# A change to a kernel

A Trainium2 kernel in Tile for eight cores. Each change is traced through the code before it is run; then its result is given, and at the end why.

## The inputs

From the reference program:

~~~python
kernel_name = 'mk_decoder_postln_d1_seqx_r8_51a411'
~~~

The reference program's inputs, by name, type and shape, before any split over the cores:

~~~text
x: bfloat16 [4, 256, 256]
ctx_512: bfloat16 [4, 256, 64]
L0_attn_Wq: bfloat16 [256, 256]
L0_attn_Wk: bfloat16 [256, 64]
L0_attn_Wv: bfloat16 [256, 64]
L0_attn_Wo: bfloat16 [256, 256]
L0_xattn_W0: bfloat16 [8, 64, 32]
L0_xattn_a_self0: bfloat16 [8, 32]
L0_xattn_a_neigh0: bfloat16 [8, 32]
L0_xattn_b0: bfloat16 [8, 32]
L0_xattn_W1: bfloat16 [8, 256, 32]
L0_xattn_a_self1: bfloat16 [8, 32]
L0_xattn_a_neigh1: bfloat16 [8, 32]
L0_xattn_b1: bfloat16 [8, 32]
L0_ffn_gate_w: bfloat16 [256, 8]
L0_ffn_gate_b: bfloat16 [8]
L0_ffn_w1: bfloat16 [8, 256, 1024]
L0_ffn_b1: bfloat16 [8, 1024]
L0_ffn_w2: bfloat16 [8, 1024, 256]
L0_ffn_b2: bfloat16 [8, 256]
~~~

## The kernel

This version passes the check below. Parts that the changes do not touch are left out, as marked.

~~~python
import numpy as np
import concourse.bass as bass
from concourse import mybir
from concourse.kernels.custom_comms.operand import DstId, remote_transfer
from concourse.libnrt import PhysicalAddress, get_dma_mask_from_physical, logical_to_physical_core_id
BF = mybir.dt.bfloat16
F32 = mybir.dt.float32
F32R = mybir.dt.float32r
U32 = mybir.dt.uint32
I32 = mybir.dt.int32
ACT = mybir.ActivationFunctionType
ALU = mybir.AluOpType
AX = mybir.AxisListType
ENG = mybir.EngineType
G8 = [list(range(8))]
ISQ = float(1.0 / np.sqrt(np.float32(8.0)))
def input_shard_spec():
    return {
        "x": (("core_a", "core_b"), None, None),
        "ctx_512": (("core_a", "core_b"), None, None),
    }
def _tables():
# ... lines 23 to 32 left out
    heads = ((row // 8)[:, None] == (row // 8)[None, :]).astype(np.float32)
    grp = ((row[:, None] // 4) == np.arange(8)[None, :]).astype(np.float32)
    rep = ((row[:, None] % 4) == np.arange(4)[None, :]).astype(np.float32)
    hmask = np.concatenate([((row // 32)[:, None] + 4 * kb == np.arange(8)[None, :]) for kb in range(2)], 1).astype(np.float32)
    misc = np.concatenate([maskj, iota, heads, grp, rep, hmask], 1)
    causal, bias = [], []
    for r in range(2):
        causal.append((row[:, None] <= (2 * np.arange(64) + r)[None, :]).astype(np.float32))
        bias.append(np.where(np.arange(256)[None, :] <= (2 * row + r)[:, None], 0.0, -1.0e30).astype(np.float32))
    sel = np.zeros((16, 8, 128), np.float32)
    for h in range(8):
        sel[8 + h, h] = 1.0
    c = np.ascontiguousarray
    return c(rope), c(misc), c(np.stack(causal)), c(np.stack(bias)), sel.reshape(16, 1024)
def _route(arm, rank, sender=None):
    def phys_of(r):
        return logical_to_physical_core_id(arm.logical - arm.logical % 8 + r, arm.node_id_4, trn_type="TRN2")
    phys = phys_of(rank)
    mask = get_dma_mask_from_physical(arm.pa.phys if sender is None else phys_of(sender), phys)
    pa = PhysicalAddress.from_phys(phys)
    return DstId(rid=pa.rid, pnc=pa.pnc), [e for e in range(16) if mask >> e & 1]
def _mask(engines):
    return sum(1 << e for e in engines)
def kernel(tc, ins, outs):
    nc = tc.nc
# ... lines 58 to 64 left out
    with (
        tc.tile_pool(name="sb", bufs=1) as sb,
        tc.tile_pool(name="wk", bufs=3) as wk,
        tc.tile_pool(name="ps_sc", bufs=4, space=bass.MemoryType.PSUM) as ps_sc,
        tc.tile_pool(name="ps_mm", bufs=2, space=bass.MemoryType.PSUM) as ps_mm,
        tc.tile_pool(name="ps_pv", bufs=2, space=bass.MemoryType.PSUM) as ps_pv,
        tc.manual_schedule(),
    ):
        def sct(name):
            return ps_sc.tile([128, 512], F32, name=name, tag="sc")
        def mmt(name):
            return ps_mm.tile([128, 512], F32, name=name, tag="mm")
        def pvt(name):
            return ps_pv.tile([128, 512], F32, name=name, tag="pv")
        wz = sb.tile([128, 512], BF, name="wz")
        nc.vector.memset(wz[:], 0.0)
        identf = sb.tile([128, 128], F32, name="identf")
        nc.gpsimd.memset(identf[:], 0.0)
        nc.gpsimd.affine_select(out=identf[:], in_=identf[:], compare_op=ALU.not_equal, fill=1.0, base=0, pattern=[[-1, 128]], channel_multiplier=1)
        ident = sb.tile([128, 128], BF, name="ident")
        nc.gpsimd.tensor_copy(ident[:], identf[:])
        def busy(dst, n, w=512):
            for _ in range(n):
                nc.tensor.matmul(dst[:, 0:w], lhsT=wz[:, 0:128], rhs=wz[:, 0:w], start=True, stop=True)
        busy(pvt("warm"), 7)
        x_sb = sb.tile([128, 2, 256], BF, name="x_sb")
        nc.sync.dma_start(out=x_sb[:], in_=ins["x"][0].rearrange("(t p) d -> p t d", p=128))
        wkk = sb.tile([128, 2, 64], BF, name="wkk")
        nc.scalar.dma_start(out=wkk[:], in_=ins["L0_attn_Wk"].rearrange("(k p) n -> p k n", p=128))
        wq = sb.tile([128, 2, 256], BF, name="wq")
        nc.scalar.dma_start(out=wq[:], in_=ins["L0_attn_Wq"].rearrange("(k p) n -> p k n", p=128))
        rope = sb.tile([128, 2, 256], F32, name="rope")
        nc.sync.dma_start(out=rope[:], in_=rope_t[:, :].rearrange("p (s n) -> p s n", s=2))
        misc = sb.tile([128, misc_np.shape[1]], F32, name="misc")
        nc.scalar.dma_start(out=misc[:], in_=misc_t[:, :])
        maskj = misc[:, 0:4]
        iota8 = misc[:, 4:12]
        heads = misc[:, 12:140]
        grp8 = misc[0:32, 140:148]
        rep4 = misc[0:32, 148:152]
        hmask = misc[:, 152:168].rearrange("p (b h) -> p b h", b=2)
        wv = sb.tile([128, 2, 64], BF, name="wv")
        nc.scalar.dma_start(out=wv[:], in_=ins["L0_attn_Wv"].rearrange("(k p) n -> p k n", p=128))
        pe_par = nc.tensor.snap(nc.tensor.partition_id() % 2)
        dve_par = nc.vector.snap(nc.vector.partition_id() % 2)
        sp_par = nc.sync.snap(nc.sync.partition_id() % 2)
        pool_par = nc.gpsimd.snap(nc.gpsimd.partition_id() % 2)
        pool_opar = nc.gpsimd.snap(1 - pool_par)
        cmask = sb.tile([128, 64], F32, name="cmask")
        nc.sync.dma_start(out=cmask[:], in_=causal_t[bass.ds(sp_par, 1), :, :].rearrange("a p f -> (a p) f"))
        ctx = sb.tile([128, 2, 64], BF, name="ctx")
        nc.sync.dma_start(out=ctx[:], in_=ins["ctx_512"][0].rearrange("(i two) d -> i two d", two=2))
        w0 = sb.tile([64, 8, 32], BF, name="w0")
        nc.sync.dma_start(out=w0[:], in_=ins["L0_xattn_W0"].rearrange("h f o -> f h o"))
        def bload(key, rows, n, eng=nc.sync):
            t = sb.tile([rows, n], BF, name="bc_" + key)
            ap = ins[key][:]
            if len(ins[key].shape) == 2:
                ap = ap.rearrange("h o -> (h o)")
            eng.dma_start(out=t[:], in_=ap.rearrange("(a n) -> a n", a=1).broadcast_to([rows, n]))
            return t
        arow = sb.tile([8, 128], BF, name="arow")
        for i, key in enumerate(("a_self0", "a_neigh0", "a_self1", "a_neigh1")):
            nc.sync.dma_start(out=arow[2 * i:2 * i + 2, :], in_=ins["L0_xattn_" + key].rearrange("(b h) o -> b (h o)", b=2))
        b0r = bload("L0_xattn_b0", 1, 256, nc.gpsimd)
        selr = sb.tile([128, 8, 128], F32R, name="selr")
        nc.vector.memset(selr[:].bitcast(F32), 0.0)
        t0 = sb.tile([128, 384], F32R, name="t0")
        t1o = sb.tile([128, 128], F32R, name="t1o")
        t1n = sb.tile([128, 128], F32R, name="t1n")
        for t in (t0, t1o, t1n):
            nc.vector.memset(t[:].bitcast(F32), 0.0)
        nc.gpsimd.dma_start(out=selr[0:16].bitcast(F32), in_=sel_t[:, :].rearrange("k (h n) -> k h n", h=8))
        fw1 = sb.tile([128, 8, 2, 1024], BF, name="fw1")
        fw2 = sb.tile([128, 8, 8, 256], BF, name="fw2")
        def wload(e):
            nc.sync.dma_start(out=fw1[:, e], in_=ins["L0_ffn_w1"][e].rearrange("(k p) f -> p k f", p=128))
            nc.sync.dma_start(out=fw2[:, e], in_=ins["L0_ffn_w2"][e].rearrange("(b p) d -> p b d", p=128))
        wload(0)
        wo = sb.tile([64, 4, 256], BF, name="wo")
# ... lines 145 to 147 left out
        xq = sb.tile([128, 256], BF, name="xq")
        nc.sync.dma_start(out=xq[:], in_=ins["x"][0].rearrange("(i two) d -> i two d", two=2)[:, bass.ds(sp_par, 1), :])
        w1g = sb.tile([128, 2, 8, 32], BF, name="w1g")
        for k in range(2):
            nc.sync.dma_start(out=w1g[:, k], in_=ins["L0_xattn_W1"][:, 128 * k:128 * k + 128, :].rearrange("h f o -> f h o"))
        cbias = sb.tile([128, 256], F32, name="cbias")
        nc.sync.dma_start(out=cbias[:], in_=bias_t[bass.ds(sp_par, 1), :, :].rearrange("a p f -> (a p) f"))
        b1r = bload("L0_xattn_b1", 1, 256)
        for e in range(1, 5):
            wload(e)
        gb = bload("L0_ffn_gate_b", 128, 8)
        gw = sb.tile([128, 2, 8], BF, name="gw")
        nc.sync.dma_start(out=gw[:], in_=ins["L0_ffn_gate_w"].rearrange("(k p) e -> p k e", p=128))
        fb1 = sb.tile([64, 128], BF, name="fb1")
        nc.sync.dma_start(out=fb1[:], in_=ins["L0_ffn_b1"].rearrange("e (b p) -> (e b) p", p=128))
        fb2 = sb.tile([8, 256], BF, name="fb2")
        nc.sync.dma_start(out=fb2[:], in_=ins["L0_ffn_b2"][:, :])
        nc.scalar.preload_act_table_set("natural_log_exp_and_others")
        vpad = sb.tile([128, 2, 8 * 144], F32R, name="vpad", tag="vpad")
# ... lines 167 to 169 left out
        eps_t = sb.tile([128, 1], F32, name="eps_t")
        nc.gpsimd.memset(eps_t[:], 1e-5)
        lnbig = sb.tile([128, 1], F32, name="lnbig")
        nc.gpsimd.memset(lnbig[:], float(np.log(1e10)))
        ones_r = sb.tile([1, 128], BF, name="ones_r")
        nc.gpsimd.memset(ones_r[:], 1.0)
        ones_c = sb.tile([128, 1], F32, name="ones_c")
        nc.gpsimd.memset(ones_c[:], 1.0)
        identr = sb.tile([128, 128], F32R, name="identr")
        nc.gpsimd.tensor_copy(identr[:], identf[:])
        wkr = sb.tile([128, 2, 2, 256], BF, name="wkr")
        wk_src = wkk[:].rearrange("p k (g d) -> p (k g) d", g=8)[:, :, None, :].broadcast_to([128, 16, 4, 8])
        wk_src2 = wkk[:].rearrange("p k (g n two) -> p (k g) n two", g=8, two=2)
        nc.vector.tensor_copy(wkr[:, 0].rearrange("p k (g r d) -> p (k g) r d", g=8, r=4), wk_src)
        wk_dst = wkr[:, 1].rearrange("p k (g r n two) -> p (k g) r n two", g=8, r=4, two=2)
        for i in range(2):
            nc.vector.tensor_copy(wk_dst[:, :, :, :, i], wk_src2[:, :, None, :, 1 - i].broadcast_to([128, 16, 4, 4]))
        wqs = sb.tile([128, 2, 256], BF, name="wqs")
        wq_p = wq[:].rearrange("p k (n two) -> p (k n) two", two=2)
        wqs_p = wqs[:].rearrange("p k (n two) -> p (k n) two", two=2)
        for i in range(2):
            nc.scalar.copy(wqs_p[:, :, i], wq_p[:, :, 1 - i])
        xT = sb.tile([128, 2, 256], BF, name="xT")
        for k in range(2):
            tp = ps_mm.tile([128, 256], BF, name="tp", tag="mm")
            for t in range(2):
                nc.tensor.transpose(tp[:, 128 * t:128 * t + 128], x_sb[:, t, 128 * k:128 * k + 128], ident[:])
            nc.vector.tensor_copy(xT[:, k, :], tp[:])
        xTo = xT[:].rearrange("p k (i two) -> p k two i", two=2)
        rope_own = rope[:].rearrange("p s (i two) -> p s two i", two=2)
        kT = sb.tile([128, 2, 256], F32R, name="kT")
        qr = sb.tile([128, 2, 128], F32, name="qr")
        qbd = sb.tile([128, 2, 4, 128], F32R, name="qbd", tag="qbd")
        kps, qps = [], []
        def proj(b):
            kp = mmt("kp") if b == 0 else pvt("kp")
            qp = mmt("qp") if b == 0 else pvt("qp")
            kps.append(kp)
            qps.append(qp)
            for i in range(2):
                for k in range(2):
                    nc.tensor.matmul(kp[:, 256 * i:256 * i + 256], lhsT=wkr[:, i, k, 128 * b:128 * b + 128], rhs=xT[:, k, :], start=(k == 0), stop=(k == 1))
            for i, w in ((0, wq), (1, wqs)):
                for k in range(2):
                    nc.tensor.matmul(qp[:, 128 * i:128 * i + 128], lhsT=w[:, k, 128 * b:128 * b + 128], rhs=xTo[:, k, bass.ds(pe_par, 1), :], start=(k == 0), stop=(k == 1))
        def rotate(b):
            kt = wk.tile([128, 2, 256], F32, name="kt", bufs=2)
            nc.vector.tensor_tensor(kt[:].rearrange("p s n -> p (s n)"), kps[b][:], rope[:].rearrange("p s n -> p (s n)"), op=ALU.mult)
            nc.gpsimd.tensor_tensor(kT[:, b, :], kt[:, 0, :], kt[:, 1, :], op=ALU.add)
            qt = wk.tile([128, 2, 128], F32, name="qt", bufs=2)
            nc.vector.tensor_tensor(qt[:].rearrange("p s (a n) -> p s a n", a=1), qps[b][:, 0:256].rearrange("p (s a n) -> p s a n", s=2, a=1), rope_own[:, :, bass.ds(dve_par, 1), :], op=ALU.mult)
            nc.vector.tensor_tensor(qr[:, b], qt[:, 0, :], qt[:, 1, :], op=ALU.add)
            for j in range(4):
                if j < 2 or (b == 1 and j < 3):
                    nc.vector.tensor_scalar(qbd[:, b, j, :], qr[:, b], maskj[:, j:j + 1], None, op0=ALU.mult)
                elif b == 0:
                    nc.scalar.activation(qbd[:, b, j, :], qr[:, b], ACT.Copy, scale=maskj[:, j:j + 1])
                else:
                    nc.gpsimd.tensor_scalar(qbd[:, b, j, :], qr[:, b], maskj[:, j:j + 1], None, op0=ALU.mult)
        proj(0)
        proj(1)
        vp = qps[1]
        for t in range(2):
            for k in range(2):
                nc.tensor.matmul(vp[:, 256 + 64 * t:320 + 64 * t], lhsT=xT[:, k, 128 * t:128 * t + 128], rhs=wv[:, k, :], start=(k == 0), stop=(k == 1))
        rotate(0)
        cm4 = cmask[:, None, :].broadcast_to([128, 4, 64])
        def qk(b, t, gi):
            sc = sct("sc")
            rows = slice(32 * gi, 32 * gi + 32)
            if t == 0:
                nc.tensor.matmul(sc[:], lhsT=kT[rows, b, 0:128], rhs=qbd[rows, b].rearrange("p j q -> p (j q)"), start=True, stop=True, tile_position=(32 * gi, 0))
            else:
                nc.tensor.matmul(sc[:, 0:256].rearrange("p (j q) -> p j q", j=4), lhsT=kT[rows, b, 128:256], rhs=qbd[rows, b, :, 64:128], start=True, stop=True, tile_position=(32 * gi, 0))
            return sc
        def expo(t, sc):
            w = 128 if t == 0 else 64
            pt = wk.tile([128, 4, w], F32R, name=f"pt{t}", tag=f"pt{t}", bufs=6)
            nc.scalar.activation(pt[:], sc[:, 0:4 * w].rearrange("p (j q) -> p j q", j=4), ACT.Exp, scale=ISQ)
            return pt
        def mask(pt, eng=nc.vector):
            eng.tensor_tensor(pt[:, :, 0:64], pt[:, :, 0:64].bitcast(F32), cm4, op=ALU.mult)
        def pv_acc(b, t, gi, pt):
            g = 4 * b + gi
            lhs = vpad[:, t, 136 * g:136 * g + 128]
            lo = pvs[0][:, 0:256].rearrange("p (j q) -> p j q", j=4)
            hi = pvs[1][:, 0:256].rearrange("p (j q) -> p j q", j=4)
            if t == 0:
                nc.tensor.matmul(lo, lhsT=lhs, rhs=pt[:, :, 0:64], start=(g == 0), stop=(g == 7))
                nc.tensor.matmul(hi, lhsT=lhs, rhs=pt[:, :, 64:128], start=(g == 0), stop=False)
            else:
                nc.tensor.matmul(hi, lhsT=lhs, rhs=pt[:], start=False, stop=(g == 7))
        oT = sb.tile([64, 4, 128], F32R, name="oT")
        def normalise(half):
            src = pvs[half]
            lns = wk.tile([64, 256], F32, name="lns", tag="pt1", bufs=6)
            nc.scalar.activation(lns[:], src[64:128, 0:256], ACT.Ln)
            rs = wk.tile([64, 256], F32, name="rs", tag="pt1", bufs=6)
            nc.scalar.activation(rs[:], lns[:], ACT.Exp, scale=-1.0)
            yield
            nc.vector.tensor_tensor(oT[:, :, 64 * half:64 * half + 64], src[0:64, 0:256].rearrange("p (j q) -> p j q", j=4), rs[:].rearrange("p (j q) -> p j q", j=4), op=ALU.mult)
        tiles = [(b, t, gi) for b, t in ((0, 0), (1, 0), (0, 1), (1, 1)) for gi in range(4)]
        busy(mmt("busy"), 4)
        scs = [qk(*tiles[i]) for i in range(4)]
        pts = [expo(0, sc) for sc in scs]
        prep = ps_mm.tile([128, 392], BF, name="prep", tag="mm")
        for r in range(2):
            nc.tensor.transpose(prep[0:64, 136 + 128 * r:264 + 128 * r], ctx[:, r, :], ident[:])
        for b in range(2):
            nc.tensor.transpose(prep[:, 64 * b:64 * b + 64], w0[:].rearrange("p h o -> p (h o)")[:, 128 * b:128 * b + 128], ident[0:64, 0:64])
        nc.tensor.transpose(prep[:, 128:136], arow[:], ident[0:8, 0:8])
        busy(mmt("busy"), 5)
        rotate(1)
        for t in range(2):
            nc.vector.tensor_copy(vdiag[:, t, :, 0:8], vp[:, 256 + 64 * t:320 + 64 * t].rearrange("p (g d) -> p g d", g=8))
        pvs = [pvt("pva"), pvt("pvb")]
        wor = sb.tile([64, 4, 256], F32R, name="wor")
        for i in range(4):
            mask(pts[i], nc.gpsimd if i == 3 else nc.vector)
        w0T = sb.tile([128, 128], BF, name="w0T")
        av = sb.tile([128, 2, 2, 2, 8], BF, name="av")
        wsn0 = sb.tile([64, 16], F32R, name="wsn0")
        cT = sb.tile([64, 2, 128], BF, name="cT")
        cTr = sb.tile([64, 2, 128], F32R, name="cTr")
        kmx = sb.tile([128, 2], F32, name="kmx")
        qmx = sb.tile([128, 2], F32, name="qmx")
        okf = sb.tile([128, 2], F32, name="okf")
        oki = sb.tile([1, 1], I32, name="oki")
        def bound(stage):
            if stage == 0:
                nc.vector.tensor_reduce(qmx[:], qr[:], axis=AX.X, op=ALU.max, apply_absolute_value=True)
                nc.vector.tensor_reduce(kmx[:], kT[:].bitcast(F32), axis=AX.X, op=ALU.max, apply_absolute_value=True)
                nc.vector.tensor_tensor(qmx[:], qmx[:], kmx[:], op=ALU.mult)
            elif stage == 1:
                bdp = mmt("bdp")
                nc.tensor.matmul(bdp[:, 0:2], lhsT=heads, rhs=qmx[:], start=True, stop=True)
                nc.vector.tensor_scalar(okf[:], bdp[:, 0:2], float(np.float32(60.0 / ISQ)), None, op0=ALU.is_le)
            else:
                okp = mmt("okp")
                nc.tensor.matmul(okp[0:1, 0:2], lhsT=ones_c[:], rhs=okf[:], start=True, stop=True)
                nc.vector.tensor_reduce(oki[:], okp[0:1, 0:2], axis=AX.X, op=ALU.min)
        def spread_s(bank, b, s):
            nc.tensor.matmul(bank[:].rearrange("p (h n) -> p h n", h=2), lhsT=s, rhs=identr[:, 2 * b:2 * b + 2, None].broadcast_to([128, 2, 256]), start=True, stop=False, skip_group_check=True)
        def spread_t(bank, b, t, c0, w):
            for i in range(2):
                nc.tensor.matmul(bank[:, 256 * i + c0:256 * i + c0 + w], lhsT=selr[:, 2 * b + i, :], rhs=t, start=False, stop=False, skip_group_check=True)
        def bend(A, bank, b, c0, c1, eng):
            src = bank[:].rearrange("p (h n) -> p h n", h=2)[:, :, c0:c1]
            if eng is nc.scalar:
                nc.scalar.activation(A[:, 2 * b:2 * b + 2, c0:c1], src, ACT.Relu, scale=-0.8)
            else:
                nc.vector.tensor_scalar(A[:, 2 * b:2 * b + 2, c0:c1], src, 0.0, -0.8, op0=ALU.min, op1=ALU.mult)
        def addback(A, bank, b, c0, c1):
            dst = bank[:].rearrange("p (h n) -> p h n", h=2)[:, :, c0:c1]
            nc.tensor.matmul(dst, lhsT=identr[:], rhs=A[:, 2 * b:2 * b + 2, c0:c1], start=False, stop=False, skip_group_check=True)
        A0 = sb.tile([128, 8, 256], F32R, name="A0", tag="A")
        feat0 = sb.tile([128, 2, 8, 66], BF, name="feat0")
        nc.gpsimd.memset(feat0[:, :, :, 32:33], 1.0)
        nc.gpsimd.memset(feat0[:, :, :, 65:66], 0.0)
        fs0 = sb.tile([128, 2, 8, 32], F32, name="fs0")
        for i in range(4, 22, 2):
            pair = (i, i + 1)
            if i < 16:
                scs = [qk(*tiles[k]) for k in pair]
                pts += [expo(tiles[i][1], sc) for sc in scs]
            if i == 8:
                fp = mmt("fp")
                for r in range(2):
                    nc.tensor.matmul(fp[:, 256 * r:256 * r + 256], lhsT=cT[:, r, :], rhs=w0[:].rearrange("p h o -> p (h o)"), start=True, stop=False)
                    nc.tensor.matmul(fp[:, 256 * r:256 * r + 256], lhsT=ones_r[:], rhs=b0r[:], start=False, stop=True)
            if i == 10:
                wsp = mmt("wsp")
                for b in range(2):
                    nc.tensor.matmul(wsp[0:64, 0:16].rearrange("p (s h) -> p s h", s=2), lhsT=w0T[:, 64 * b:64 * b + 64], rhs=av[:, 0, :, b, :], start=(b == 0), stop=(b == 1))
                nc.vector.tensor_copy(wsn0[:], wsp[0:64, 0:16])
            if i == 12:
                bound(1)
            if i == 14:
                stp = mmt("stp")
                nc.tensor.matmul(stp[0:16, 0:256], lhsT=wsn0[:], rhs=cTr[:].rearrange("p r n -> p (r n)"), start=True, stop=True)
                nc.tensor.matmul(stp[0:16, 256:384].rearrange("p (a n) -> p a n", a=1), lhsT=wsn0[:], rhs=cTr[:, bass.ds(pe_par, 1), :], start=True, stop=True)
            if i == 16:
                w1Tp = ps_sc.tile([128, 2, 256], BF, name="w1Tp", tag="sc")
                for b in range(2):
                    for k in range(2):
                        nc.tensor.transpose(w1Tp[:, b, 128 * k:128 * k + 128], w1g[:, k].rearrange("p h o -> p (h o)")[:, 128 * b:128 * b + 128], ident[:])
                bound(2)
            if i >= 6:
                for k in pair:
                    pv_acc(*tiles[k - 6], pts[k - 6])
            if i < 16:
                for k in pair:
                    mask(pts[k], nc.gpsimd if k in (5, 7, 9, 11, 13) else nc.vector)
            if i == 4:
                nc.vector.tensor_copy(cT[:].rearrange("p r n -> p (r n)"), prep[0:64, 136:392])
                nc.gpsimd.tensor_copy(cTr[:], cT[:])
                nc.vector.tensor_copy(w0T[:], prep[:, 0:128])
                for l in range(2):
                    nc.vector.tensor_tensor(av[:, l], prep[:, 128 + 4 * l:132 + 4 * l].rearrange("p (s b) -> p s b", s=2)[:, :, :, None].broadcast_to([128, 2, 2, 8]), hmask[:, None].broadcast_to([128, 2, 2, 8]), op=ALU.mult)
            if i == 6:
                bound(0)
            if i == 14:
                nc.vector.tensor_copy(t0[0:16], stp[0:16, 0:384])
                nc.gpsimd.tensor_copy(wor[:], wo[:])
                nc.scalar.copy(fs0[:].rearrange("p r h o -> p (r h o)"), fp[:])
            if i == 16:
                okv = nc.values_load(oki[0:1, 0:1], engines=[ENG.PE, ENG.Activation, ENG.DVE], min_val=0, max_val=128)
                norm0, norm1 = normalise(0), normalise(1)
                next(norm0)
                next(norm0, None)
        next(norm1)
        banks0 = {}
        w1T = sb.tile([128, 2, 256], BF, name="w1T")
        def spread0(b):
            banks0[b] = sct("tb")
            spread_s(banks0[b], b, t0[:, 256:384])
            spread_t(banks0[b], b, t0[:, 0:256], 0, 256)
        spread0(0)
        spread0(1)
        bend(A0, banks0[0], 0, 0, 256, nc.vector)
        bend(A0, banks0[1], 1, 0, 256, nc.scalar)
        next(norm1, None)
        nc.scalar.copy(w1T[:], w1Tp[:])
        w1r = sb.tile([128, 2, 272], F32R, name="w1r")
        nc.gpsimd.tensor_copy(w1r[:, :, 0:256], w1g[:].rearrange("p k h o -> p k (h o)"))
        wide = tc.alloc_semaphore("wide")
        with tc.If(okv < 128):
            fs = [wk.tile([128, 2, 256], F32, name="fs", tag="pt0", bufs=6) for _ in range(2)]
            ft = fs[0][:].rearrange("p a n -> p (a n)").rearrange("p (j q) -> p j q", j=4)
            sel32 = [wk.tile([32, 4, 128], F32R, name="sel32", tag="pt0", bufs=6) for _ in range(2)]
            mx = sb.tile([128, 32], F32, name="mx")
            mbd = wk.tile([32, 4, 128], F32R, name="mbd", tag="pt0", bufs=6)
            fe = wk.tile([128, 4, 128], F32R, name="fe", tag="pt0", bufs=6)
            fl = wk.tile([64, 256], F32, name="fl", tag="pt1", bufs=6)
            fp0, fp1 = mmt("fp0"), mmt("fp1")
            finished = {}
            with tc.tile_critical(name="wide", done=finished):
                count = [0]
                def step(eng, ops):
                    if count[0]:
                        eng.wait_ge(wide, count[0])
                    for what, a, kw in ops:
                        last = getattr(eng, what)(*a, **kw)
                    last.then_inc(wide, 1)
                    count[0] += 1
                def op(what, *a, **kw):
                    return (what, a, kw)
                V, S, T = nc.vector, nc.scalar, nc.tensor
                step(V, [op("tensor_copy", sel32[c][:], grp8[:, 4 * c:4 * c + 4, None].broadcast_to([32, 4, 128])) for c in range(2)])
                for g in range(8):
                    rows = slice(32 * (g % 4), 32 * (g % 4) + 32)
                    step(T, [
                        op("matmul", (fp0, fp1)[j // 2][:, 256 * (j % 2):256 * (j % 2) + 256], lhsT=qbd[rows, g // 4, j, :], rhs=kT[rows, g // 4, :], start=(j % 2 == 0), stop=True, tile_position=(32 * (g % 4), 0), skip_group_check=True)
                        for j in range(4)
                    ])
                    for c, fp in enumerate((fp0, fp1)):
                        step(V, [op("tensor_tensor", fs[c][:], fp[:].rearrange("p (j n) -> p j n", j=2), cbias[:, None, :].broadcast_to([128, 2, 256]), op=ALU.add)])
                    step(V, [op("tensor_reduce", mx[:, 4 * g + 2 * c:4 * g + 2 * c + 2], fs[c][:], axis=AX.X, op=ALU.max) for c in range(2)])
                step(T, [op("transpose", fp0[0:32, 0:128], mx[:], identf[:])])
                step(V, [op("scalar_tensor_tensor", mbd[:], fp0[0:32, None, 0:128].broadcast_to([32, 4, 128]), -1.0, rep4[:, :, None].broadcast_to([32, 4, 128]), op0=ALU.mult, op1=ALU.mult)])
                for t in range(2):
                    q0, w = 64 * t, 128 - 64 * t
                    for g in range(8):
                        b, rows = g // 4, slice(32 * (g % 4), 32 * (g % 4) + 32)
                        sc = fp1[:, 0:4 * w].rearrange("p (j q) -> p j q", j=4)
                        step(T, [op("matmul", sc, lhsT=sel32[g // 4][:, g % 4, :], rhs=mbd[:, :, q0:128], start=True, stop=False)])
                        step(T, [op("matmul", sc, lhsT=kT[rows, b, 128 * t:128 * t + 128], rhs=qbd[rows, b, :, q0:128], start=False, stop=True, tile_position=(32 * (g % 4), 0))])
                        step(V, [op("tensor_scalar", ft[:, :, 0:w], sc, 0.0, None, op0=ALU.min)])
                        step(S, [op("activation", fe[:, :, 0:w], ft[:, :, 0:w], ACT.Exp, scale=ISQ)])
                        step(V, [op("tensor_tensor", fe[:, :, 0:64], fe[:, :, 0:64].bitcast(F32), cm4, op=ALU.mult)])
                        lhs = vpad[:, t, 136 * g:136 * g + 128]
                        hi = pvs[1][:, 0:256].rearrange("p (j q) -> p j q", j=4)
                        if t == 0:
                            step(T, [
                                op("matmul", pvs[0][:, 0:256].rearrange("p (j q) -> p j q", j=4), lhsT=lhs, rhs=fe[:, :, 0:64], start=(g == 0), stop=(g == 7)),
                                op("matmul", hi, lhsT=lhs, rhs=fe[:, :, 64:128], start=(g == 0), stop=False),
                            ])
                        else:
                            step(T, [op("matmul", hi, lhsT=lhs, rhs=fe[:, :, 0:64], start=False, stop=(g == 7))])
                for half in range(2):
                    step(S, [op("activation", fl[:], pvs[half][64:128, 0:256], ACT.Ln)])
                    step(S, [op("activation", fl[:], fl[:], ACT.Exp, scale=-1.0)])
                    step(V, [op("tensor_tensor", oT[:, :, 64 * half:64 * half + 64], pvs[half][0:64, 0:256].rearrange("p (j q) -> p j q", j=4), fl[:].rearrange("p (j q) -> p j q", j=4), op=ALU.mult)])
                finished[(wide, count[0])] = [*fs, *sel32, mx, mbd, fe, fl, fp0, fp1, pvs[0], pvs[1], oT]
        yp = mmt("yp")
        nc.tensor.matmul(yp[:, 0:256], lhsT=ident[:], rhs=xq[:], start=True, stop=False)
        for j in range(4):
            nc.tensor.matmul(yp[:, 0:256], lhsT=oT[:, j, :], rhs=wor[:, j, :], start=False, stop=(j == 3))
        for b in (2, 3):
            spread0(b)
        bend(A0, banks0[2], 2, 0, 256, nc.scalar)
        for r in range(2):
            nc.gpsimd.tensor_copy(feat0[:, r, :, 0:32], fs0[:, r])
            nc.gpsimd.tensor_tensor(feat0[:, r, :, 33:65], fs0[:, r], feat0[:, r, :, 0:32], op=ALU.subtract)
        def ln_stats(src, nm, st=None):
            if st is None:
                st = sb.tile([128, 6], F32, name="st" + nm)
                nc.vector.bn_stats(st[:], src)
            mv = sb.tile([128, 2], F32, name="mv" + nm)
            nc.vector.bn_aggr(mv[:], st[:])
            lv = sb.tile([128, 1], F32, name="lv" + nm)
            nc.scalar.activation(lv[:], mv[:, 1:2], ACT.Ln, bias=eps_t[:])
            rstd = sb.tile([128, 1], F32, name="rstd" + nm)
            nc.scalar.activation(rstd[:], lv[:], ACT.Exp, scale=-0.5)
            return mv, rstd
        def layernorm(dst, src, nm, st=None):
            mv, rstd = ln_stats(src, nm, st)
            nc.vector.tensor_scalar(dst, src, mv[:, 0:1], rstd[:], op0=ALU.subtract, op1=ALU.mult)
        x1d = sb.tile([128, 256], F32, name="x1d")
        x1 = sb.tile([128, 256], F32, name="x1")
        st1 = sb.tile([128, 6], F32, name="st1")
        nc.vector.bn_stats(st1[:], yp[:, 0:256])
        mv1 = sb.tile([128, 2], F32, name="mv1")
        nc.vector.bn_aggr(mv1[:], st1[:])
        nc.vector.tensor_scalar(x1d[:], yp[:, 0:256], mv1[:, 0:1], None, op0=ALU.subtract)
        lv1, std1, big1, rstd1 = [sb.tile([128, 1], F32, name=n) for n in ("lv1", "std1", "big1", "rstd1")]
# ... lines 486 to 492 left out
        mk0 = sb.tile([128, 2, 128], F32, name="mk0")
        nc.vector.tensor_scalar(mk0[:], x1v, std1[:], big1[:], op0=ALU.subtract, op1=ALU.mult)
        nc.scalar.activation(rstd1[:], lv1[:], ACT.Exp, scale=-0.5)
        wsp1 = pvt("wsp1")
        for k in range(2):
            for b in range(2):
                nc.tensor.matmul(wsp1[:, 16 * k:16 * k + 16].rearrange("p (s h) -> p s h", s=2), lhsT=w1T[:, b, 128 * k:128 * k + 128], rhs=av[:, 1, :, b, :], start=(b == 0), stop=(b == 1))
        mk1 = sb.tile([128, 2, 128], F32, name="mk1")
        for i, par in enumerate((pool_par, pool_opar)):
            nc.gpsimd.tensor_scalar(mk1[:, i:i + 1, :], x1v[:, bass.ds(par, 1), :], std1[:], big1[:], op0=ALU.subtract, op1=ALU.mult)
        nc.gpsimd.tensor_scalar(x1[:], x1d[:], rstd1[:], None, op0=ALU.mult)
        def gat(l, banks, feats, mk, A, finish):
            mkf = mk[:].rearrange("p r i -> p (r i)")
            nm = sb.tile([128, 8], F32, name=f"nm{l}")
            P = sb.tile([128, 8, 256], BF, name=f"P{l}", tag="P")
            e = sb.tile([128, 9, 256], F32, name=f"e{l}", tag="vpad")
            pos = [mmt("po") for _ in range(2)]
            ptps, PTs = {}, {}
            spun = []
            def spin(n):
                for _ in range(n):
                    spun.append(n)
                    nc.tensor.matmul(pos[1][:, 256:512], lhsT=wz[:, 0:128], rhs=wz[:, 0:256], start=len(spun) == 1, stop=False, skip_group_check=True)
            def te(h):
                nc.vector.tensor_tensor_reduce(out=e[:, h, :], in0=banks[h // 2][:, 256 * (h % 2):256 * (h % 2) + 256], in1=mkf, scale=-1.0, scalar=3.0e38, op0=ALU.add, op1=ALU.min, accum_out=nm[:, h:h + 1])
                nc.scalar.activation(P[:, h, :], e[:, h, :], ACT.Exp, bias=nm[:, h:h + 1], scale=-1.0)
            def pt_pe(hp):
                ptps[hp] = ps_pv.tile([128, 2, 2, 128], BF, name="ptp", tag="pv")
                for hh in range(2):
                    for r in range(2):
                        nc.tensor.transpose(ptps[hp][:, hh, r, :], P[:, 2 * hp + hh, 128 * r:128 * r + 128], ident[:])
            def pt_evac(hp):
                PTs[hp] = wk.tile([128, 2, 2, 128], BF, name="PT", tag="PT")
                nc.vector.tensor_copy(PTs[hp][:], ptps[hp][:])
            def pv(hp):
                pov = pos[hp // 2][:, 0:132].rearrange("p (h c) -> p h c", h=4)
                for hh in range(2):
                    h4, h = 2 * (hp % 2) + hh, 2 * hp + hh
                    for r in range(2):
                        nc.tensor.matmul(pov[:, h4, :], lhsT=PTs[hp][:, hh, r, :], rhs=feats[r][:, h, 0:33], start=(h4 == 0 and r == 0), stop=False, skip_group_check=True)
                        nc.tensor.matmul(pov[:, h4, 0:32], lhsT=PTs[hp][:, hh, r, :], rhs=feats[r][:, h, 33:65], start=False, stop=(r == 1), skip_group_check=True)
            rcs, zs, exs, ms = {}, {}, {}, {}
            def norm_a(half):
                pov = pos[half][:, 0:132].rearrange("p (h c) -> p h c", h=4)
                rcs[half] = sb.tile([128, 4, 1], F32, name=f"rc{l}{half}")
                nc.vector.reciprocal(rcs[half][:], pov[:, :, 32:33])
            def norm_b(half):
                pov = pos[half][:, 0:132].rearrange("p (h c) -> p h c", h=4)
                zs[half] = sb.tile([128, 128], F32, name=f"z{l}{half}")
                nc.vector.tensor_tensor(zs[half][:].rearrange("p (h o) -> p h o", h=4), pov[:, :, 0:32], rcs[half][:].broadcast_to([128, 4, 32]), op=ALU.mult)
                exs[half] = sb.tile([128, 128], F32, name=f"ex{l}{half}")
                nc.scalar.activation(exs[half][:], zs[half][:], ACT.Exp)
            def norm_c(half):
                ms[half] = sb.tile([128, 128], F32, name=f"m{l}{half}")
                if l == 0:
                    (nc.vector if half else nc.gpsimd).tensor_scalar(ms[half][:], zs[half][:], 0.0, None, op0=ALU.max)
                else:
                    nc.vector.scalar_tensor_tensor(ms[half][:], zs[half][:], 0.0, x1[:, 128 * half:128 * half + 128], op0=ALU.max, op1=ALU.add)
            def elu(half, dst):
                nc.vector.scalar_tensor_tensor(dst, exs[half][:], 1.0, ms[half][:], op0=ALU.min, op1=ALU.add)
            if l == 0:
                for h in range(4):
                    te(h)
                    if h == 0:
                        nc.scalar.copy(w1r[:, :, 256:272], wsp1[:, 0:32].rearrange("p (k n) -> p k n", k=2))
            else:
                for b in range(4):
                    spread_t(banks[b], b, t1n[:], 128, 128)
                    bend(A, banks[b], b, 128, 256, nc.scalar if b else nc.vector)
                for b in range(4):
                    addback(A, banks[b], b, 128, 256)
# ... lines 564 to 588 left out
        hT = sb.tile([128, 2, 128], F32R, name="hT")
        def fin0(elu, norm_a, norm_b, norm_c):
            hs, hTps = [], []
            for half in range(2):
                hs.append(sb.tile([128, 128], F32, name=f"h{half}"))
                hTps.append(pvt("hTp"))
            def turn(half):
                elu(half, hs[half][:])
                nc.tensor.transpose(hTps[half][:, 0:128], hs[half][:], identf[:])
            def proj1(k):
                nc.tensor.matmul(t1p[0:16, 0:128], lhsT=w1r[:, k, 256:272], rhs=hT[:, k, :], start=(k == 0), stop=(k == 1))
                nc.tensor.matmul(f1p[:, 0:256], lhsT=hT[:, k, :], rhs=w1r[:, k, 0:256], start=False, stop=(k == 1), skip_group_check=True)
# ... lines 601 to 620 left out
        A1 = sb.tile([128, 8, 256], F32R, name="A1", tag="A")
        fs1 = sb.tile([128, 8, 32], F32, name="fs1")
# ... lines 623 to 629 left out
        f1o = sb.tile([128, 8, 66], BF, name="f1o")
        f1n = sb.tile([128, 8, 66], BF, name="f1n")
        nc.gpsimd.memset(f1o[:, :, 32:33], 1.0)
        nc.gpsimd.memset(f1o[:, :, 65:66], 0.0)
        def split():
            nc.gpsimd.tensor_copy(f1o[:, :, 0:32], fs1[:])
            nc.gpsimd.tensor_tensor(f1o[:, :, 33:65], fs1[:], f1o[:, :, 0:32], op=ALU.subtract)
        def swap(mine, theirs, width, meanwhile=None):
            with tc.collective(replica_groups=G8, shared_outs=[theirs], sems=2) as cc:
                passed = cc.remote_sem_update_broadcast(cc.sems[1]).ins
                for arm in tc.SwitchCoreId([ENG.Pool], n=512):
                    dst, eng = _route(arm, (arm.logical % 8) ^ 1)
                    cc.remote_dma_fused([remote_transfer(dst_ids=[dst], dma_engine_mask=_mask(eng[:width]), remote_sem=cc.sems[0].sem, src=mine, dst=theirs)])
                if meanwhile:
                    meanwhile()
                cc.wait_inc(cc.sems[0], width, acquire=[theirs])
                cc.wait_inc(cc.sems[1], passed.remote_sem_inc(), block_collective=True)
        swap(t1o[0:16], t1n[0:16], 8, split)
        swap(f1o[:], f1n[:], 16)
# ... lines 649 to 651 left out
        x2p = sb.tile([128, 256], F32, name="x2p")
        st2 = sb.tile([128, 2, 6], F32, name="st2")
        def fin1(elu, norm_a, norm_b, norm_c):
            for half in range(2):
                if half:
                    norm_a(1)
                    norm_b(1)
                    norm_c(1)
                part = x2p[:, 128 * half:128 * half + 128]
                elu(half, part)
                nc.vector.bn_stats(st2[:, half, :], part)
        gat(1, banks1, [f1o[:], f1n[:]], mk1, A1, fin1)
        x2 = sb.tile([128, 256], F32, name="x2")
# ... lines 665 to 668 left out
        gwf = sb.tile([128, 2, 8], F32, name="gwf")
        nc.gpsimd.tensor_copy(gwf[:], gw[:])
        b2r = sb.tile([8, 256], F32R, name="b2r")
        nc.gpsimd.tensor_copy(b2r[:], fb2[:])
        b1p = ps_mm.tile([128, 64], BF, name="b1p", tag="mm")
        nc.tensor.transpose(b1p[:], fb1[:], ident[0:64, 0:64])
        b1T = sb.tile([128, 64], F32, name="b1T")
# ... lines 676 to 680 left out
        x2Tb = sb.tile([128, 2, 128], BF, name="x2Tb")
        nc.vector.tensor_copy(x2Tb[:].rearrange("p k n -> p (k n)"), x2Tp[:, 0:256])
        nc.vector.tensor_copy(b1T[:], b1p[:])
        x2T = sb.tile([128, 2, 128], F32, name="x2T")
        nc.vector.tensor_copy(x2T[:].rearrange("p k n -> p (k n)"), x2Tp[:, 0:256])
        hids = []
        def gemm1(e):
            hid = wk.tile([128, 8, 128], BF, name="hid", tag="pt0", bufs=6)
            for q in range(2):
                hp = sct("hp")
                for f in range(4):
                    fb = 4 * q + f
                    for k in range(2):
                        nc.tensor.matmul(hp[:, 128 * f:128 * f + 128], lhsT=fw1[:, e, k, 128 * fb:128 * fb + 128], rhs=x2Tb[:, k, :], start=(k == 0), stop=(k == 1))
                for f in range(4):
                    fb = 4 * q + f
                    nc.scalar.activation(hid[:, fb, :], hp[:, 128 * f:128 * f + 128], ACT.Gelu_apprx_tanh, bias=b1T[:, 8 * e + fb:8 * e + fb + 1])
            hids.append(hid)
# ... lines 699 to 702 left out
        lg = sb.tile([128, 8], F32, name="lg")
        nc.vector.tensor_tensor(lg[:], lgp[:, 0:8], gb[:], op=ALU.add)
        mx8 = sb.tile([128, 8], F32, name="mx8")
        nc.vector.max(mx8[:], lg[:])
        ix8 = sb.tile([128, 8], U32, name="ix8")
        nc.vector.max_index(ix8[:], mx8[:], lg[:])
        ixf = sb.tile([128, 2], F32, name="ixf")
        nc.vector.tensor_copy(ixf[:], ix8[:, 0:2])
        dl = sb.tile([128, 1], F32, name="dl")
        nc.vector.tensor_tensor(dl[:], mx8[:, 0:1], mx8[:, 1:2], op=ALU.subtract)
        th = sb.tile([128, 1], F32, name="th")
        nc.scalar.activation(th[:], dl[:], ACT.Tanh, scale=0.5)
        wt = sb.tile([128, 2], F32, name="wt")
        nc.vector.tensor_scalar(wt[:, 0:1], th[:], 0.5, 0.5, op0=ALU.mult, op1=ALU.add)
        nc.vector.tensor_scalar(wt[:, 1:2], th[:], -0.5, 0.5, op0=ALU.mult, op1=ALU.add)
        oh = sb.tile([128, 2, 8], F32, name="oh")
        for k in range(2):
            nc.vector.tensor_scalar(oh[:, k, :], iota8, ixf[:, k:k + 1], wt[:, k:k + 1], op0=ALU.is_equal, op1=ALU.mult)
        comb = sb.tile([128, 8], F32, name="comb")
        nc.vector.tensor_tensor(comb[:], oh[:, 0, :], oh[:, 1, :], op=ALU.add)
        gemm1(1)
        acc = sb.tile([128, 256], F32, name="acc")
        cbT = sb.tile([8, 128], F32R, name="cbT")
# ... lines 726 to 742 left out
        ob = sb.tile([128, 256], BF, name="ob")
        layernorm(ob[:], acc[:], "3")
        oall = sb.tile([128, 8, 256], BF, name="oall", tag="qbd")
# ... lines 746 to 758 left out
~~~

## The check

Each version is built for the chip and then run in the instruction-level simulator with its race detector on. The run must end, and the outputs must be finite and agree with the reference within bounds. A version can fail by a data race, a semaphore race, a deadlock, NaN or inf, wrong values, a read of memory that it has not written, or a refusal by the build. The simulator fills memory that was never written with NaN and refuses most reads of bytes that still belong to an earlier tile. Tile gives a tile its slot at its first write; tiles of one tag take their slots in the order in which the code first writes them, while other ready work may be reordered; a deadlock over slots is found when the kernel is built.

## Change 1, to the kernel above

~~~diff
--- before.py
+++ after.py
@@ -233,6 +233,21 @@
             for k in range(2):
                 nc.tensor.matmul(vp[:, 256 + 64 * t:320 + 64 * t], lhsT=xT[:, k, 128 * t:128 * t + 128], rhs=wv[:, k, :], start=(k == 0), stop=(k == 1))
         rotate(0)
+        prep = ps_mm.tile([128, 392], BF, name="prep", tag="mm")
+        for r in range(2):
+            nc.tensor.transpose(prep[0:64, 136 + 128 * r:264 + 128 * r], ctx[:, r, :], ident[:])
+        for b in range(2):
+            nc.tensor.transpose(prep[:, 64 * b:64 * b + 64], w0[:].rearrange("p h o -> p (h o)")[:, 128 * b:128 * b + 128], ident[0:64, 0:64])
+        nc.tensor.transpose(prep[:, 128:136], arow[:], ident[0:8, 0:8])
+        preps = sb.tile([128, 392], BF, name="preps")
+        nc.scalar.copy(preps[:], prep[:])
+        w0T = preps[:, 0:128]
+        cT = preps[0:64, 136:392].rearrange("p (r n) -> p r n", r=2)
+        av = sb.tile([128, 2, 2, 2, 8], BF, name="av")
+        for l in range(2):
+            nc.gpsimd.tensor_tensor(av[:, l], preps[:, 128 + 4 * l:132 + 4 * l].rearrange("p (s b) -> p s b", s=2)[:, :, :, None].broadcast_to([128, 2, 2, 8]), hmask[:, None].broadcast_to([128, 2, 2, 8]), op=ALU.mult)
+        cTr = sb.tile([64, 2, 128], F32R, name="cTr")
+        nc.gpsimd.tensor_copy(cTr[:], cT)
         cm4 = cmask[:, None, :].broadcast_to([128, 4, 64])
         def qk(b, t, gi):
             sc = sct("sc")
@@ -272,13 +287,14 @@
         busy(mmt("busy"), 4)
         scs = [qk(*tiles[i]) for i in range(4)]
         pts = [expo(0, sc) for sc in scs]
-        prep = ps_mm.tile([128, 392], BF, name="prep", tag="mm")
+        small = mmt("small")
+        for b in range(2):
+            nc.tensor.matmul(small[0:64, 404:420].rearrange("p (s h) -> p s h", s=2), lhsT=w0T[:, 64 * b:64 * b + 64], rhs=av[:, 0, :, b, :], start=(b == 0), stop=(b == 1))
+        fp = mmt("fp")
         for r in range(2):
-            nc.tensor.transpose(prep[0:64, 136 + 128 * r:264 + 128 * r], ctx[:, r, :], ident[:])
-        for b in range(2):
-            nc.tensor.transpose(prep[:, 64 * b:64 * b + 64], w0[:].rearrange("p h o -> p (h o)")[:, 128 * b:128 * b + 128], ident[0:64, 0:64])
-        nc.tensor.transpose(prep[:, 128:136], arow[:], ident[0:8, 0:8])
-        busy(mmt("busy"), 5)
+            nc.tensor.matmul(fp[:, 256 * r:256 * r + 256], lhsT=cT[:, r, :], rhs=w0[:].rearrange("p h o -> p (h o)"), start=True, stop=False)
+            nc.tensor.matmul(fp[:, 256 * r:256 * r + 256], lhsT=ones_r[:], rhs=b0r[:], start=False, stop=True)
+        busy(pvt("busy"), 1)
         rotate(1)
         for t in range(2):
             nc.vector.tensor_copy(vdiag[:, t, :, 0:8], vp[:, 256 + 64 * t:320 + 64 * t].rearrange("p (g d) -> p g d", g=8))
@@ -286,11 +302,7 @@
         wor = sb.tile([64, 4, 256], F32R, name="wor")
         for i in range(4):
             mask(pts[i], nc.gpsimd if i == 3 else nc.vector)
-        w0T = sb.tile([128, 128], BF, name="w0T")
-        av = sb.tile([128, 2, 2, 2, 8], BF, name="av")
         wsn0 = sb.tile([64, 16], F32R, name="wsn0")
-        cT = sb.tile([64, 2, 128], BF, name="cT")
-        cTr = sb.tile([64, 2, 128], F32R, name="cTr")
         kmx = sb.tile([128, 2], F32, name="kmx")
         qmx = sb.tile([128, 2], F32, name="qmx")
         okf = sb.tile([128, 2], F32, name="okf")
@@ -301,13 +313,11 @@
                 nc.vector.tensor_reduce(kmx[:], kT[:].bitcast(F32), axis=AX.X, op=ALU.max, apply_absolute_value=True)
                 nc.vector.tensor_tensor(qmx[:], qmx[:], kmx[:], op=ALU.mult)
             elif stage == 1:
-                bdp = mmt("bdp")
-                nc.tensor.matmul(bdp[:, 0:2], lhsT=heads, rhs=qmx[:], start=True, stop=True)
-                nc.vector.tensor_scalar(okf[:], bdp[:, 0:2], float(np.float32(60.0 / ISQ)), None, op0=ALU.is_le)
+                nc.tensor.matmul(small[:, 384:386], lhsT=heads, rhs=qmx[:], start=True, stop=True)
+                nc.vector.tensor_scalar(okf[:], small[:, 384:386], float(np.float32(60.0 / ISQ)), None, op0=ALU.is_le)
             else:
-                okp = mmt("okp")
-                nc.tensor.matmul(okp[0:1, 0:2], lhsT=ones_c[:], rhs=okf[:], start=True, stop=True)
-                nc.vector.tensor_reduce(oki[:], okp[0:1, 0:2], axis=AX.X, op=ALU.min)
+                nc.tensor.matmul(small[0:1, 386:388], lhsT=ones_c[:], rhs=okf[:], start=True, stop=True)
+                nc.vector.tensor_reduce(oki[:], small[0:1, 386:388], axis=AX.X, op=ALU.min)
         def spread_s(bank, b, s):
             nc.tensor.matmul(bank[:].rearrange("p (h n) -> p h n", h=2), lhsT=s, rhs=identr[:, 2 * b:2 * b + 2, None].broadcast_to([128, 2, 256]), start=True, stop=False, skip_group_check=True)
         def spread_t(bank, b, t, c0, w):
@@ -332,52 +342,36 @@
             if i < 16:
                 scs = [qk(*tiles[k]) for k in pair]
                 pts += [expo(tiles[i][1], sc) for sc in scs]
+            if i == 4:
+                nc.vector.tensor_copy(wsn0[:], small[0:64, 404:420])
             if i == 8:
-                fp = mmt("fp")
-                for r in range(2):
-                    nc.tensor.matmul(fp[:, 256 * r:256 * r + 256], lhsT=cT[:, r, :], rhs=w0[:].rearrange("p h o -> p (h o)"), start=True, stop=False)
-                    nc.tensor.matmul(fp[:, 256 * r:256 * r + 256], lhsT=ones_r[:], rhs=b0r[:], start=False, stop=True)
-            if i == 10:
-                wsp = mmt("wsp")
-                for b in range(2):
-                    nc.tensor.matmul(wsp[0:64, 0:16].rearrange("p (s h) -> p s h", s=2), lhsT=w0T[:, 64 * b:64 * b + 64], rhs=av[:, 0, :, b, :], start=(b == 0), stop=(b == 1))
-                nc.vector.tensor_copy(wsn0[:], wsp[0:64, 0:16])
-            if i == 12:
-                bound(1)
+                nc.tensor.matmul(small[0:16, 0:256], lhsT=wsn0[:], rhs=cTr[:].rearrange("p r n -> p (r n)"), start=True, stop=True)
+                nc.tensor.matmul(small[0:16, 256:384].rearrange("p (a n) -> p a n", a=1), lhsT=wsn0[:], rhs=cTr[:, bass.ds(pe_par, 1), :], start=True, stop=True)
             if i == 14:
-                stp = mmt("stp")
-                nc.tensor.matmul(stp[0:16, 0:256], lhsT=wsn0[:], rhs=cTr[:].rearrange("p r n -> p (r n)"), start=True, stop=True)
-                nc.tensor.matmul(stp[0:16, 256:384].rearrange("p (a n) -> p a n", a=1), lhsT=wsn0[:], rhs=cTr[:, bass.ds(pe_par, 1), :], start=True, stop=True)
-            if i == 16:
-                w1Tp = ps_sc.tile([128, 2, 256], BF, name="w1Tp", tag="sc")
-                for b in range(2):
-                    for k in range(2):
-                        nc.tensor.transpose(w1Tp[:, b, 128 * k:128 * k + 128], w1g[:, k].rearrange("p h o -> p (h o)")[:, 128 * b:128 * b + 128], ident[:])
                 bound(2)
             if i >= 6:
                 for k in pair:
                     pv_acc(*tiles[k - 6], pts[k - 6])
             if i < 16:
                 for k in pair:
-                    mask(pts[k], nc.gpsimd if k in (5, 7, 9, 11, 13) else nc.vector)
-            if i == 4:
-                nc.vector.tensor_copy(cT[:].rearrange("p r n -> p (r n)"), prep[0:64, 136:392])
-                nc.gpsimd.tensor_copy(cTr[:], cT[:])
-                nc.vector.tensor_copy(w0T[:], prep[:, 0:128])
-                for l in range(2):
-                    nc.vector.tensor_tensor(av[:, l], prep[:, 128 + 4 * l:132 + 4 * l].rearrange("p (s b) -> p s b", s=2)[:, :, :, None].broadcast_to([128, 2, 2, 8]), hmask[:, None].broadcast_to([128, 2, 2, 8]), op=ALU.mult)
+                    mask(pts[k], nc.gpsimd if k in (7, 9, 13) else nc.vector)
             if i == 6:
                 bound(0)
+            if i == 12:
+                bound(1)
             if i == 14:
-                nc.vector.tensor_copy(t0[0:16], stp[0:16, 0:384])
                 nc.gpsimd.tensor_copy(wor[:], wo[:])
-                nc.scalar.copy(fs0[:].rearrange("p r h o -> p (r h o)"), fp[:])
-            if i == 16:
-                okv = nc.values_load(oki[0:1, 0:1], engines=[ENG.PE, ENG.Activation, ENG.DVE], min_val=0, max_val=128)
+                nc.scalar.copy(t0[0:16], small[0:16, 0:384])
                 norm0, norm1 = normalise(0), normalise(1)
                 next(norm0)
+                nc.vector.tensor_copy(fs0[:].rearrange("p r h o -> p (r h o)"), fp[:])
                 next(norm0, None)
+        w1Tp = ps_sc.tile([128, 2, 256], BF, name="w1Tp", tag="sc")
+        for b in range(2):
+            for k in range(2):
+                nc.tensor.transpose(w1Tp[:, b, 128 * k:128 * k + 128], w1g[:, k].rearrange("p h o -> p (h o)")[:, 128 * b:128 * b + 128], ident[:])
         next(norm1)
+        okv = nc.values_load(oki[0:1, 0:1], engines=[ENG.PE, ENG.Activation, ENG.DVE], min_val=0, max_val=128)
         banks0 = {}
         w1T = sb.tile([128, 2, 256], BF, name="w1T")
         def spread0(b):
~~~

### Trace

1. The diff, in order.
   - Hunk 1: `prep` (tag "mm", 2 slots) moves to just after `rotate(0)`. A new SBUF tile `preps` [128, 392] BF is filled by `nc.scalar.copy(preps[:], prep[:])`. `w0T` and `cT` become views of `preps`; `av` and `cTr` are built on gpsimd.
   - Hunk 2: `small` and `fp` (tag "mm") are written before `rotate(1)`. `small` columns 404:420 take the wsp product. A `busy` goes to tag "pv" (2 slots).
   - Hunk 3: the old `w0T`, `av`, `cT`, `cTr` tiles go.
   - Hunk 4: `bound(1)` and `bound(2)` use `small` columns 384:386 and 386:388.
   - Hunk 5: the wsn0 copy runs at i == 4 and the stp products at i == 8 into `small[0:16, 0:384]`. The t0 copy goes to scalar, the fs0 copy to vector, the masks of 5 and 11 to vector. `norm0` runs at i == 14; `w1Tp` and `okv` follow the loop.

2. "mm" slots. First writes in order: tp, tp, kp(0), qp(0), prep, busy, small, fp. `rotate(0)` is the last reader of kp(0) and qp(0) and comes before prep. `prep` has one reader, the scalar copy, so `small` can follow it, and `fp` can follow `busy`. `small` and `fp` then hold both slots until i == 14. No other `mmt` is first written before then, since bdp, okp, stp and wsp are gone. The next are fp0 and fp1 in the If and then yp. No cycle.

3. "pv" slots. Does `busy(pvt("busy"), 1)`, coded before `rotate(1)`, deadlock? Both slots hold kp(1) and qp(1). The busy matmul waits for the read of `kps[1]` by the DVE in `rotate(1)`. That DVE op needs kps[1], rope and a kt buffer, none of which comes from PE work after the busy. PE stalls and resumes. Then pva and pvb follow once busy and qp(1) are done. qp(1) ends with the vdiag copies from `vp`, which are DVE work needing nothing later from PE. Closed.

4. Which bytes of `prep` are written?
   - `nc.tensor.transpose(prep[0:64, 136 + 128 * r:264 + 128 * r], ctx[:, r, :], ident[:])`: ctx[:, r, :] is [128, 64], so the output is [64, 128]. r = 0 fills columns 136:264 and r = 1 fills 264:392, on partitions 0 to 63 only.
   - `prep[:, 64 * b:64 * b + 64]`: w0 slices [64, 128] give [128, 64]; columns 0:128 on all partitions.
   - `prep[:, 128:136]` from arow [8, 128]: columns 128:136 on all partitions.

   Partitions 64 to 127 of columns 136:392 are written by nothing. That block is 64 partitions by 256 bf16, bytes 272 to 783 of the bank.

5. Who reads that block? The before-version read `prep[0:64, 136:392]`, `prep[:, 0:128]` and narrow slices of 128:136, all of them written. The new line `nc.scalar.copy(preps[:], prep[:])` reads all 128 partitions over columns 0:392, including the hole. Could a transpose fill the hole as a side effect? The Trainium skill's PSUM page says that inactive partitions of a written quadrant keep their data, and that a PE transpose of 2-byte elements writes paired slots along the free dimension. Outputs on partitions 0 to 63 also end exactly at a quadrant boundary. Nothing reaches partitions 64 to 127.

6. What lies in the hole? The slot held kp(0) or qp(0) before. kp(0) was written over `256 * i` for i = 0, 1, so 512 fp32 on all 128 partitions. qp(0) was written over columns 0:256 fp32, bytes 0 to 1023. Either covers bytes 272 to 783 on partitions 64 to 127. So the copy reads bytes that still belong to an earlier tile. That the views `cT` (`preps[0:64, ...]`) and `w0T` (`preps[:, 0:128]`) never use the copied hole does not help: the read of PSUM itself is what the simulator refuses, and the copy runs on every core and every schedule.

7. `small` and its has_written bits. The wsp pair b = 0 (start) and b = 1 (stop) is adjacent on PE with no other write to `small` between. Each later product is a single start/stop matmul. Per the skill's PSUM page, `first_mm` clears bits and not data, so the results at 404:420, 0:384 and 384:388 stay. Column ranges are disjoint: 0:256, 256:384, 384:386, 386:388, 404:420. PE against DVE or ACT accesses in that bank are ordered by Tile's same-bank tracking within one tensor. Closed.

8. Producers before readers. `wsn0` is copied at i == 4, and the stp products at i == 8 read it and `cTr` (gpsimd). `qmx` comes at i == 6, `bound(1)` at the end of i == 12, `bound(2)` at i == 14 reading okf. `values_load` comes after the loop. `t0[0:16]` is written by scalar from `small[0:16, 0:384]`, before `spread0`. Legal: gpsimd reads only SBUF (`preps`, `hmask`, `cT`), never PSUM.

9. `norm0` at i == 14. pvs[0] accumulates tiles 0 to 7. `pv_acc(*tiles[k - 6])` reaches tile 7 at i == 12 with k = 13, so the sum is complete. The slots of "pt1" number 6: indices 8 to 15 take eight tiles, then lns and rs are the ninth and tenth. They wait for tiles 10 and 11, freed by `pv_acc` at i == 16 on PE. Those need masks 10 and 11, which are DVE work ahead of the oT multiply. PE at i == 16 waits on nothing behind the Ln on scalar, so no cycle. At the last trip, i = 20, tiles 14 and 15 need masks already queued ahead of oT on DVE.

10. `w1Tp` after the loop takes an "sc" slot. With tb 0 and tb 1 that is three of four, and the w1T scalar copy frees it as before. Closed.

11. Weighing. Slots, accumulation bits, order and engine legality of the other new accesses hold up. The certain fault is the whole-tile evacuation of `prep`: 64 partitions by 256 columns are read that this tile never wrote and that kp(0) or qp(0) left behind. It is met early, before any attention result, and depends on no schedule. The operand shapes themselves are legal, so the build should accept the kernel. The forecast is a refused read of another tile's bytes.

Verdict before the run: it reads memory that it has not written, or goes out of bounds (chance of passing: 4 in 100).

### Result

The version read memory that it had not written, or went out of bounds.

~~~text
concourse.bass_interp.WorkerFailure: Worker process crashed during simulation: 1 (exit code 1), 2 (exit code 1), 3 (exit code 1), 4 (exit code 1), 5 (exit code 1), 6 (exit code 1), 7 (exit code 1), 8 (exit code 1)
Worker 1 raised RuntimeError: Attempt to read data for psum tensor prep_271 (id: 8) accessed memory that's potentially conflicting with
- kp_237 (line 76, id: 4)
(The other workers' errors are in this exception's `raised`, and on stderr.)
~~~

## Trying a fix

Steps 4 to 6 found this fault. The refused tile `prep_271` is `prep`, read whole by `nc.scalar.copy(preps[:], prep[:])`; `kp_237` is the earlier `kp` whose bytes fill the unwritten block, partitions 64 to 127 of columns 136:392. The copy must cover only the written regions.

~~~diff
--- before.py
+++ after.py
@@ -241,5 +241,6 @@
         nc.tensor.transpose(prep[:, 128:136], arow[:], ident[0:8, 0:8])
         preps = sb.tile([128, 392], BF, name="preps")
-        nc.scalar.copy(preps[:], prep[:])
+        nc.scalar.copy(preps[:, 0:136], prep[:, 0:136])
+        nc.scalar.copy(preps[0:64, 136:392], prep[0:64, 136:392])
         w0T = preps[:, 0:128]
         cT = preps[0:64, 136:392].rearrange("p (r n) -> p r n", r=2)
~~~

The transposes write columns 0:136 on all partitions and 136:392 on partitions 0 to 63, exactly what the two copies read. The views `w0T` and `cT` and the slices for `av` stay inside those regions. No tile is added, and the tile that takes `prep`'s slot waits for one more ScalarE read. The build already accepted the slot order. The remaining risk is a fault in the moved `small`, `norm0` or `values_load` work that the early stop hid. Chance of passing: 88 in 100.

The patched version passed the check.

The run confirms the fault and its repair; the patched version was not run on a chip. The patch cures the fault: the two copies read the written rectangles and nothing else of `prep`. It gives up the single evacuation instruction and keeps the rest of the change. The printed code shows no other place with this slip. That the moved `small`, `norm0` and `values_load` work raises no further fault is shown for the simulator.

## Why change 1 failed

The rule is the checker's, stated in the section "The check": most reads of bytes that still belong to an earlier tile are refused, and this copy's read was, whether or not the values are used later. Before the change each evacuation of `prep` named a written rectangle, such as `prep[0:64, 136:392]` for `cT`, so the block was never touched.

On a chip the stale block would be copied into `preps[64:128, 136:392]`. The printed readers are `w0T` (columns 0:128), `cT` (partitions 0:64) and the `av` slices (columns 128:136), so the printed code shows no reader of it. Only the checker objects; not run on a chip.

The trace in hindsight. The forecast was right, by the right cause, and steps 4 to 6 decided it. Step 6 left open "kp(0) or qp(0)"; the message settles it as `kp`.

Step 2 holds: by its list of first writes over two slots, `prep` and `busy` follow kp(0) and qp(0), and `small` and `fp` follow `prep` and `busy`; the message shows `prep` on the bytes of `kp`.

The doubts over the "pv" busy, `small`'s shared bank and the earlier `norm0` are settled for the simulator by the patched version, which keeps all three.

To carry over. When several partial reads of a tile are merged into one whole-tile evacuation, compare the rectangle read with the union of rectangles written, partitions as well as columns, and look up who held the slot before.
